# A change to a kernel

A Trainium2 kernel in raw Bass. Each change is traced through the code before it is run; then its result is given, and at the end why.

## The inputs

From the reference program:

~~~python
kernel_name = 'mk_gnn_preln_d1_gnn_r8_3d1fe4'
_drawn_inputs = setup_inputs
def setup_inputs(seed: int=0):
    np.random.seed(seed)
    _w = jnp.asarray
    def _rec_inputs():
        import jax
        import jax.numpy as jnp
        _gk = jax.random.key(seed)
        x = -0.0002117 + 1 * jax.random.normal(jax.random.fold_in(_gk, 1), (12500, 256), jnp.float32)
        src = jax.random.randint(jax.random.fold_in(_gk, 2), (200000,), 0, 12500, jnp.int32)
        dst = jax.random.randint(jax.random.fold_in(_gk, 3), (200000,), 0, 12500, jnp.int32)
        _o = jnp.argsort(dst, stable=True)
        src = src[_o]
        dst = dst[_o]
        return (x, src, dst)
    x, src, dst = _rec_inputs()
    def _L0_gnn_setup():
        import jax, jax.numpy as jnp
        import numpy as np
        N = 12500
        D = 256
        E = 37500
        BN_EPS = 1e-05
        def _batchnorm(x, gamma, beta):
            mean = jnp.mean(x, axis=0)
            var = jnp.var(x, axis=0)
            return (x - mean) * jax.lax.rsqrt(var + BN_EPS) * gamma + beta
        key = jax.random.key(seed)
        ks = jax.random.split(key, 8)
        h = jax.random.normal(ks[0], (N, D), dtype=jnp.float32)
        edge_index = jax.random.randint(ks[1], (2, E), 0, N, dtype=jnp.int64)
        W1 = jax.random.normal(ks[2], (D, 2 * D), dtype=jnp.float32) / np.sqrt(D)
        b1 = jnp.zeros((2 * D,), dtype=jnp.float32)
        g1 = jnp.ones((2 * D,), dtype=jnp.float32)
        bt1 = jnp.zeros((2 * D,), dtype=jnp.float32)
        W2 = jax.random.normal(ks[3], (2 * D, D), dtype=jnp.float32) / np.sqrt(2 * D)
        b2 = jnp.zeros((D,), dtype=jnp.float32)
        g2 = jnp.ones((D,), dtype=jnp.float32)
        bt2 = jnp.zeros((D,), dtype=jnp.float32)
        eps_gin = jnp.zeros((), dtype=jnp.float32)
        return {'h': h, 'edge_index': edge_index, 'W1': W1, 'b1': b1, 'g1': g1, 'bt1': bt1, 'W2': W2, 'b2': b2, 'g2': g2, 'bt2': bt2, 'eps_gin': eps_gin}
    _L0_gnn_all = _L0_gnn_setup()
    _L0_gnn_in = {k: v for k, v in _L0_gnn_all.items() if k in ('W1', 'b1', 'g1', 'bt1', 'W2', 'b2', 'g2', 'bt2', 'eps_gin')}
    del _L0_gnn_all
    return {'x': x, 'src': src, 'dst': dst, 'L0_gnn_W1': _L0_gnn_in['W1'], 'L0_gnn_b1': _L0_gnn_in['b1'], 'L0_gnn_g1': _L0_gnn_in['g1'], 'L0_gnn_bt1': _L0_gnn_in['bt1'], 'L0_gnn_W2': _L0_gnn_in['W2'], 'L0_gnn_b2': _L0_gnn_in['b2'], 'L0_gnn_g2': _L0_gnn_in['g2'], 'L0_gnn_bt2': _L0_gnn_in['bt2'], 'L0_gnn_eps_gin': _L0_gnn_in['eps_gin']}
def setup_inputs(seed=0):
    import zlib
    import numpy as np
    out = dict(_drawn_inputs(seed))
    spreads = {'L0_gnn_b1': (0.0, 0.8),
     'L0_gnn_g1': (1.0, 0.2),
     'L0_gnn_bt1': (0.0, 0.302),
     'L0_gnn_b2': (0.0, 0.8),
     'L0_gnn_g2': (1.0, 0.2),
     'L0_gnn_bt2': (0.0, 0.1)}
    factors = {}
    for name, (base, spread) in spreads.items():
        noise = np.random.default_rng([zlib.crc32(name.encode()), seed]).standard_normal(out[name].shape)
        drawn = base * np.exp(spread * noise) if base else spread * noise
        out[name] = jnp.asarray(drawn.astype(out[name].dtype))
    for name, factor in factors.items():
        out[name] = (out[name] * factor).astype(out[name].dtype)
    return out
~~~

## The kernel

This version passes the check below. Parts that the changes do not touch are left out, as marked.

~~~python
import concourse.bass as bass
from concourse import mybir
from contextlib import ExitStack
P = 128
# ... lines 5 to 15 stand in the diff
BANK = 512
Q = 4
# ... lines 18 to 24 stand in the diff
def build(nc, x, src, dst, W1, b1, g1, bt1, W2, b2, g2, bt2, eps_gin, out):
    f32, i32 = mybir.dt.float32, mybir.dt.int32
    ALU = mybir.AluOpType
    ACT = mybir.ActivationFunctionType
    X = mybir.AxisListType.X
# ... lines 30 to 41 stand in the diff
    REDGE = E % P
# ... lines 43 to 52 stand in the diff
            return ctx.enter_context(nc.sbuf_tensor(name, shape, dt))
        def sem(name):
            return ctx.enter_context(nc.semaphore(name))
        t_dram = nc.dram_tensor("t_T", (NQ, P, FB, QN), f32, kind="Internal").ap()
# ... lines 57 to 64 stand in the diff
        assert TIN_AT >= sum(MAIN[:2])
# ... lines 66 to 90 stand in the diff
        early_ = piece[0]
        first_i = early_[0:SLOTS, 0:P].bitcast(i32)
        first_f = early_[0:SLOTS, P:2 * P]
        row0 = early_[:, 2 * P:3 * P]
        base_f = early_[:, 384:384 + NG]
        sched = early_[:, 384 + NG:384 + 2 * NG].bitcast(i32)
# ... lines 97 to 102 left out
        eps1 = sb("eps1", [P, 1])
        chk = sb("chk", [P, 4])
        flag_f = sb("flag_f", [1, 1])
        flag = sb("flag", [1, 1], i32)
# ... lines 107 to 122 stand in the diff
        x_tail = aggT[:, :, 0:QN]
        rl = [W2s.rearrange("p f d -> p (f d)").rearrange("p (f n) -> p f n", n=QN),
              sb("rl_odd", [P, DB, QN])]
        mv1 = sb("mv1", [P, FB, 2])
        sc1 = sb("sc1", [P, FB])
# ... lines 128 to 133 left out
        ps = ctx.enter_context(nc.psum_tensor("ps", [P, 8, BANK], f32))
        win_ps = [ps[0:W, b, 0:D] for b in (0, 1)]
        winT_ps = ps[:, 2, 0:DB * W].rearrange("p (f w) -> p f w", w=W)
        hT_ps, hT_last = (ps[:, b, 0:D].rearrange("p (f n) -> p f n", n=P) for b in (3, 0))
        t_ps = [ps[:, 4 + m, :] for m in range(FB)]
        tr_ps = [[ps[:, 2 + b, :] for b in (0, 1)], [ps[:, 4 + b, :] for b in (0, 1)]]
        misc_ps = ps[:, 6, :]
# ... lines 141 to 145 left out
        s_ident, s_iota, s_pad, s_zero, s_w = (sem(n) for n in ("s_ident", "s_iota", "s_pad", "s_zero", "s_w"))
        s_apart = sem("s_apart")
        s_first, s_firstf, s_firstT = sem("s_first"), sem("s_firstf"), sem("s_firstT")
        s_tab = [sem("s_tab_src"), sem("s_tab_dst")]
        s_prm, s_par = sem("s_prm"), sem("s_par")
        s_tabf, s_tr, s_trc = ([sem(f"{a}_{b}") for b in ("src", "dst")] for a in ("s_tabf", "s_tr", "s_trc"))
        s_base, s_pre, s_flagT, s_flag = sem("s_base"), sem("s_pre"), sem("s_flagT"), sem("s_flag")
# ... lines 153 to 164 stand in the diff
        s_u, s_c, s_y, s_yst = sem("s_u"), sem("s_c"), sem("s_y"), sem("s_yst")
        s_x = [sem(f"s_x{b}") for b in range(XU)]
        s_o = sem("s_o")
        s_rl, s_oT, s_sum = sem("s_rl"), sem("s_oT"), sem("s_sum")
        NTR = ceil(EB, 4)
        ZP, ZW = NZ // 24, NZ // 32
        ZV = ZP + 12 * ZW
        ZA = [ZV, ZV + NZ // 4, ZV + NZ * 5 // 12, NZ]
# ... lines 173 to 180 stand in the diff
        def over(eng, first, n, body):
            for i in range(min(first, n)):
# ... lines 183 to 186 left out
        def chunks(eng, un, n_full, body, tail):
            rounds = n_full // un
            def round_(r):
                for k in range(un):
                    body(r * un + k, k, r)
            if rounds:
                over(eng, 1, rounds, round_)
            for q in range(rounds * un, n_full):
                body(q, q % un, q // un)
            if TAILN:
                tail(n_full, n_full % un, n_full // un)
# ... lines 198 to 203 left out
        def _(sp):
# ... lines 205 to 220 left out
            for a in (b1, g1, bt1, b2, g2, bt2):
                k = a.shape[0] // P
                sp.dma_start(prm[r:r + k, :], a.rearrange("(r c) -> r c", c=P)).then_inc(s_prm, 16)
                r += k
            sp.dma_start(eps1[:, :], eps_gin.partition_broadcast(P)).then_inc(s_prm, 16)
# ... lines 226 to 234 stand in the diff
                    sp.dma_start(t_dram[q, :, :, :], tb[:, :, :]).then_inc(s_td, 16)
                else:
                    sp.dma_start(t_dram[q, :, :, 0:TAILN], tb_last[:, :, :]).then_inc(s_td, 16)
            def load_x(q, rows_=P):
                k, r = q % XU, q // XU
                if r:
                    sp.wait_ge(s_x[k], 16 * r)
# ... lines 242 to 277 stand in the diff
                            (at_tin, s_u, FB * (last[0] + 1)),
                            (at_u + 2, s_c, last[1] + 1),
                            (at_u, s_c, last[0] + 1)):
                for q in range(m, min(m + 2, NQF)):
                    sp.wait_ge(s, v)
                    load_x(q)
            if TAILN:
                sp.wait_ge(s_rl, DB)
                load_x(NQF, TAILN // 4)
        @block.gpsimd
        def _(pool):
            nc.gpsimd.memset(tab_i[0][:, EB - 1, :], 0).then_inc(s_pad, 1)
            nc.gpsimd.memset(tab_i[1][:, EB - 1, :], N).then_inc(s_pad, 1)
            nc.gpsimd.memset(ident[:, :], 0.0).then_inc(s_ident, 1)
# ... lines 292 to 318 stand in the diff
                nc.gpsimd.iota(g_iota, pattern=[[1, GW]], base=0, channel_multiplier=0,
                               allow_small_or_imprecise_dtypes=True).then_inc(s_iota, 1)
                with pool.Fori(0, TILES) as t:
                    wait_apart(pool, s_gi, t + 1)
# ... lines 323 to 331 stand in the diff
                                    x_place(q, rows_)).then_inc(s_o, 16)
            chunks(pool, XU, NQF, store_out, lambda q, k, r: store_out(q, k, r, TAILN // 4))
            pool.wait_ge(s_o, 16 * NQ)
        @block.vector
        def _(dve):
            V = nc.vector
            def partial_moments(rows_of, stats, s_stats):
                for r, o in zip(rows_of, stats):
                    last = V.bn_stats(o, r)
                last.then_inc(s_stats, 1)
            def moments(stats, mean_var, s_stats, s_mean, v):
                wait_apart(dve, s_stats, v)
                for o, m in zip(stats, mean_var):
                    last = V.bn_aggr(m, o)
                last.then_inc(s_mean, 1)
            def scale_and_shift(mean, std, shift, s_root, s_inv, s_done, v):
                dve.wait_ge(s_root, v)
                V.reciprocal(std, std).then_inc(s_inv, 1)
                dve.wait_ge(s_inv, v)
                V.scalar_tensor_tensor(shift, mean, -1.0, std, ALU.mult, ALU.mult).then_inc(s_done, 1)
            done = [0]
            def own(instruction):
                done[0] += 1
                instruction.then_inc(s_par, 1)
                dve.wait_ge(s_par, done[0])
            def zero_more(at, n):
                return V.tensor_copy(aggT[:, :, ZP + at * ZW:ZP + (at + n) * ZW], aggT[:, :, ZP:ZP + n * ZW])
            own(V.memset(row0, 0.0))
            own(V.memset(row0[0:1, :], 1.0))
            own(V.memset(aggT[:, :, ZP:ZP + ZW], 0.0))
            own(zero_more(1, 1))
# ... lines 363 to 369 stand in the diff
            dve.wait_ge(s_tab[1], TAB_LOADS)
            V.tensor_copy(tab_f[1], tab_i[1]).then_inc(s_tabf[1], 1)
            zero_more(10, 2).then_inc(s_zero, 1)
            for b in range(NTR):
# ... lines 374 to 440 stand in the diff
            dve.wait_ge(s_pre, 2)
            with dve.If(ok < 1):
                dve.wait_ge(s_iota, 3)
                V.memset(g_nb, 0.0).then_inc(s_gd, 1)
                with dve.Fori(0, TILES) as t:
                    own = t * (4 + 2 * NW) + 1
# ... lines 447 to 470 left out
                dve.wait_ge(s_gd, TILES * (4 + 2 * NW) + 1)
            def add_window(w):
                at = dve.value_load(base_i[0:1, w:w + 1], min_val=0, max_val=NT * P)
                dve.wait_ge(s_wT, w + 1)
                if w >= 1:
# ... lines 476 to 538 stand in the diff
            def batch_norm(stats_, mean_var, gT, btT, scale, shift, tmp, blocks, s_own, s_root, s_stats, v):
                dve.wait_ge(s_stats, v)
                for f in range(blocks):
                    last = V.bn_aggr(mean_var[:, f, :], stats_[:, f, :])
                last.then_inc(s_own, 1)
                dve.wait_ge(s_root, 1)
# ... lines 545 to 571 left out
        def _(act):
            S = nc.scalar
            act.preload_act_table(ACT.Sqrt)
            def zero_step(n):
                S.memzero(aggT[:, :, ZA[n]:ZA[n + 1]]).then_inc(s_zero, 1)
            zero_step(0)
            act.wait_ge(s_tab[0], TAB_LOADS)
            S.copy(tab_f[0], tab_i[0]).then_inc(s_tabf[0], 1)
            zero_step(1)
            for b in range(NTR):
# ... lines 582 to 614 stand in the diff
            def t_and_b1(q, m):
                act.wait_ge(s_t, FB * q + m + 1)
                if 1 <= q < NQF:
                    if m == 0:
                        act.wait_ge(s_td, 16 * q)
                    act.wait_ge(s_tst, FB * (q - 1) + m + 1)
# ... lines 621 to 631 stand in the diff
                with act.Fori(0, TILES) as t:
                    act.wait_ge(s_gv, t + 1)
                    S.activation(g_mv[:, 1:2], g_mv[:, 1:2], ACT.Sqrt, bias=LN_EPS).then_inc(s_gq, 1)
# ... lines 635 to 671 stand in the diff
                t_and_b1(NQF, m)
            def batch_root(mean_var, tmp, s_own, s_root):
                act.wait_ge(s_own, 1)
                S.activation(tmp[:, :], mean_var[:, :, 1], ACT.Sqrt, bias=BN_EPS).then_inc(s_root, 1)
            batch_root(mv1, tmp1, s_bn1, s_root1)
            act.wait_ge(s_bn1, 5)
            def relu1(q, k, r, n=QN):
# ... lines 679 to 681 left out
                for f in range(FB):
                    S.activation(u[:, k % 2, f, 0:n], tin[:, k % 2, f, 0:n], ACT.Relu, bias=sh1[:, f:f + 1],
                                 scale=sc1[:, f:f + 1]).then_inc(s_u, 1)
# ... lines 685 to 695 left out
        def _(pe):
# ... lines 697 to 700 left out
            def table(n, banks):
                pe.wait_ge(s_tabf[n], 1)
                for b in banks:
                    if b >= 2:
                        pe.wait_ge(s_trc[n], b - 1)
                    for m in range(min(4, EB - 4 * b)):
                        last = T.transpose(tr_ps[n][b % 2][:, m * P:(m + 1) * P], tab_f[n][:, 4 * b + m, :],
                                           ident[:, :])
                    last.then_inc(s_tr[n], 1)
            table(1, range(NTR))
# ... lines 711 to 728 stand in the diff
                if w >= 1:
                    pe.wait_ge(s_add, w)
# ... lines 731 to 737 stand in the diff
                hT = hT_ps if c < NT - 1 else hT_last
                for f in range(DB):
                    last = T.transpose(hT[:, f, 0:n], hx[0:n, f * P:(f + 1) * P], ident[0:n, 0:n])
                last.then_inc(s_hT, 1)
            def times_W1(q, m):
                if m == 0:
# ... lines 744 to 756 stand in the diff
            T.transpose(flag_ps, chk[:, 3:4], ident[:, :]).then_inc(s_flagT, 1)
            pe.wait_ge(s_flag, 1)
            ok = pe.value_load(flag[0:1, 0:1], min_val=0, max_val=1)
            with pe.If(ok < 1):
                with pe.Fori(0, TILES) as t:
                    wait_apart(pe, s_gh, t + 1)
                    with pe.Fori(0, NW) as w:
                        pe.wait_ge(s_gm, t * NW + w + 1)
                        for f in range(DB):
# ... lines 766 to 798 stand in the diff
                times_W1(NQF, m)
            def keep_warm(n, bank):
                for _ in range(n):
                    T.matmul(ps[:, bank, 0:P], ident[:, :], ident[:, :], start=True, stop=True)
            keep_warm(26, 1)
            def times_W2(q, k, r, n=QN):
                if at_least(q, 2):
                    pe.wait_ge(s_y, q - 1)
                for m in range(DB):
                    for f in range(FB):
                        if m == 0:
                            pe.wait_ge(s_u, FB * q + f + 1)
                        last = T.matmul(c_ps[k % 2][m][:, 0:n], W2s[:, f, m * P:(m + 1) * P], u[:, k % 2, f, 0:n],
# ... lines 812 to 844 left out
~~~

## The check

Each version is built for the chip and then run in the instruction-level simulator with its race detector on. The run must end, and the outputs must be finite and agree with the reference within bounds. A version can fail by a data race, a semaphore race, a deadlock, NaN or inf, wrong values, a read of memory that it has not written, or a refusal by the build. The simulator fills memory that was never written with NaN and refuses most reads of bytes that still belong to an earlier tile. The race detector takes semaphore waits and drains, with what follows from them, as order. Queue order serves between TensorE's matmuls and transposes, except in the row-tile case below; on another engine it does not order a compute instruction's write after an earlier compute instruction's read, whatever the distance. It also counts as data races, when nothing orders them, two engines on one PSUM bank and 32-partition quadrant, reads included; two matmuls from different row tiles of one tiling mode into one bank and quadrant; and two Pool instructions in which different Q7 cores both read or both write the same 16 partitions, the cores being counted from each operand's start partition. A wait on an engine's compute instruction covers its earlier compute instructions. Most reads of SBUF or PSUM bytes last written under another tensor's name are refused, padding included.

## Change 1, to the kernel above

~~~diff
--- before.py
+++ after.py
@@ -5,11 +5,10 @@
 D = 256
 F = 512
 DB, FB = D // P, F // P
-GT = 4
-GI = 4
+GT = 8
 PG = 2
-WT = GT * GI // PG
-SLOTS = GT * GI
+SLOTS = GT * PG
+RG = 4
 W = 96
 HALF = (W - 1) / 2
 LN_EPS = BN_EPS = 1e-5
@@ -18,7 +17,7 @@
 QN = Q * P
 XU = 8
 XW = Q * D
-X_FIRST = 7
+X_FIRST = 4
 X_EARLY = 16
 def ceil(a, b):
     return -(-a // b)
@@ -30,12 +29,11 @@
     N, E = x.shape[0], src.shape[0]
     NI = ceil(E, P * SLOTS)
     NT = ceil(N, P)
-    assert NI == NT and NI >= 4 and N % 4 == 0 and NI * GI <= BANK
+    assert NI == NT and NI >= 4 and N % 4 == 0 and NI * PG <= BANK
     LASTN = N - P * (NT - 1)
     NG, NE = NI * PG, NI * SLOTS
     TILES = ceil(E, P)
-    HALVES = ceil(TILES, GT)
-    assert ceil(TILES, WT) == NG and SLOTS - (NE - TILES) > WT
+    assert ceil(TILES, GT) == NG
     EB = ceil(NE, P)
     FULLB = E // (P * P)
     RROWS = E // P - FULLB * P
@@ -43,10 +41,9 @@
     NZ = NT * P + W
     GW = max(w for w in range(1, BANK + 1) if N % w == 0)
     NW = N // GW
-    LAG = 2
     NQF, NQ = N // QN, ceil(N, QN)
     TAILN = N - NQF * QN
-    assert LAG == 2 and NT % Q == 2 and TAILN == P + LASTN
+    assert NT % Q == 2 and TAILN == P + LASTN
     ctx = ExitStack()
     with ctx:
         def sb(name, shape, dt=f32):
@@ -57,8 +54,9 @@
         aggT = sb("aggT", [P, DB, NZ])
         n_early, n_w1, n_sel = max(FB * NQ * 6, 384 + 2 * NG + P), DB * F, 2 * GT * W
         n_tb, n_zt = FB * QN, DB * QN
-        ONCE = [n_early, n_w1, n_sel, n_tb, n_zt, D, D, 2 * D]
-        MAIN = [X_FIRST * XW, sum(ONCE), 2 * EB * P + NE, (SLOTS + 2 * GT) * D]
+        WORK = 7 * XW
+        ONCE = [n_early, n_w1, n_sel, n_tb, n_zt, D]
+        MAIN = [WORK, sum(ONCE), 2 * EB * P + NE, 3 * GT * D]
         U_AT = X_EARLY * XW
         TIN_AT = U_AT + 2 * FB * QN
         ST2_AT = TIN_AT + 2 * FB * QN
@@ -66,25 +64,29 @@
         assert NQF * XW <= ST2_AT
         arena = sb("arena", [P, max(sum(MAIN), ST2_AT + DB * NQ * 6)])
         work, once, tables, ring = (arena[:, sum(MAIN[:n]):sum(MAIN[:n + 1])] for n in range(4))
-        assert MAIN[0] >= 4 * EB * P and (DB + FB) * TAILN <= EB * P
+        assert WORK >= max(4 * EB * P, 3 * GT * D + 4 * D) and FB * TAILN <= EB * P and n_zt <= EB * P
         u = arena[:, U_AT:TIN_AT].rearrange("p (b f n) -> p b f n", b=2, n=QN)
         tin = arena[:, TIN_AT:ST2_AT].rearrange("p (b f n) -> p b f n", b=2, n=QN)
         st2 = arena[:, ST2_AT:ST2_AT + DB * NQ * 6].rearrange("p (f s) -> p f s", f=DB)
-        rows = ring[:, 0:SLOTS * D].rearrange("p (s d) -> p s d", d=D)
-        hrow = ring[:, SLOTS * D:].rearrange("p (b s d) -> p b s d", b=2, d=D)
+        rows = [a.rearrange("p (k d) -> p k d", d=D) for a in
+                (ring[:, 0:GT * D], ring[:, GT * D:2 * GT * D], work[:, 0:GT * D], work[:, GT * D:2 * GT * D])]
+        hrow = [a.rearrange("p (k d) -> p k d", d=D) for a in
+                (ring[:, 2 * GT * D:3 * GT * D], work[:, 2 * GT * D:3 * GT * D])]
+        after_hrow = [work[:, 3 * GT * D + n * D:3 * GT * D + (n + 1) * D] for n in range(4)]
         tab_i = [work[:, n * EB * P:(n + 1) * EB * P].bitcast(i32).rearrange("p (b e) -> p b e", e=P) for n in (0, 1)]
         tab_f = [work[:, (2 + n) * EB * P:(3 + n) * EB * P].rearrange("p (b e) -> p b e", e=P) for n in (0, 1)]
         piece = [once[:, sum(ONCE[:n]):sum(ONCE[:n + 1])] for n in range(len(ONCE))]
-        g_row, g_h = work[:, 0:D], work[:, D:2 * D]
-        g_sel = work[:, 2 * D:2 * D + GW]
-        g_iota = work[:, 1024:1024 + GW]
-        g_dst = work[:, 1600:1601]
-        g_stat, g_mv, g_nb = work[:, 1610:1616], work[:, 1620:1622], work[:, 1624:1625]
-        g_idx = work[:, 1632:1633].bitcast(i32)
+        spare = piece[3]
+        g_row, g_h = spare[:, 0:D], spare[:, D:2 * D]
+        g_sel = spare[:, 2 * D:2 * D + GW]
+        g_iota = spare[:, 1024:1024 + GW]
+        g_dst = spare[:, 1600:1601]
+        g_stat, g_mv, g_nb = spare[:, 1610:1616], spare[:, 1620:1622], spare[:, 1624:1625]
+        g_idx = spare[:, 1632:1633].bitcast(i32)
         src_i = tables[:, 0:EB * P].bitcast(i32)
         dst_f = tables[:, EB * P:2 * EB * P]
         rel = tables[:, 2 * EB * P:2 * EB * P + NE]
-        rel_g = rel.rearrange("p (g k) -> p g k", k=WT)
+        rel_g = rel.rearrange("p (g k) -> p g k", k=GT)
         idx = sb("idx", [P, SLOTS], i32)
         base_i = sb("base_i", [1, NG], i32)
         sel = piece[2].rearrange("p (b k w) -> p b k w", b=2, w=W)
@@ -107,16 +109,15 @@
         st = sb("st", [P, 2, GT, 6])
         mv = sb("mv", [P, 2, GT, 2])
         nb = sb("nb", [P, 2, GT])
-        xt = piece[5]
+        xt = (piece[5], after_hrow[2])
         xst = sb("xst", [P, 6])
         xmv = sb("xmv", [P, 2])
         xnb = sb("xnb", [P, 1])
-        hx = piece[6]
-        zt = piece[4].rearrange("p (f n) -> p f n", n=QN)
+        hx = after_hrow[3]
+        zt = [a.rearrange("p (f n) -> p f n", n=QN) for a in (piece[4], tables[:, EB * P:EB * P + n_zt])]
         tb = piece[3].rearrange("p (f n) -> p f n", n=QN)
-        zt_last = tables[:, 0:DB * TAILN].rearrange("p (f n) -> p f n", n=TAILN)
-        tb_last = tables[:, DB * TAILN:(DB + FB) * TAILN].rearrange("p (f n) -> p f n", n=TAILN)
-        win_sb = [piece[7][0:W, b * D:(b + 1) * D] for b in (0, 1)]
+        tb_last = tables[:, 0:FB * TAILN].rearrange("p (f n) -> p f n", n=TAILN)
+        win_sb = [a[0:W, :] for a in after_hrow[0:2]]
         W1s = piece[1].rearrange("p (k n) -> p k n", n=F)
         W2s = sb("W2s", [P, FB, D])
         st1 = piece[0][:, 0:FB * NQ * 6].rearrange("p (f s) -> p f s", f=FB)
@@ -153,12 +154,13 @@
         s_gd, s_gi, s_gr, s_gs, s_gh, s_gm, s_gp, s_gv, s_gq, s_gend = (
             sem(n) for n in ("s_gd", "s_gi", "s_gr", "s_gs", "s_gh", "s_gm", "s_gp", "s_gv", "s_gq", "s_gend"))
         s_idx = sem("s_idx")
-        s_rows = [sem(f"s_rows{j}") for j in range(GI)]
+        s_rows = [sem(f"s_rows{r}") for r in range(RG)]
         s_bn, s_mv, s_sd, s_rstd, s_st, s_h, s_sel, s_agg, s_add = (
             sem(n) for n in ("s_bn", "s_mv", "s_sd", "s_rstd", "s_st", "s_h", "s_sel", "s_agg", "s_add"))
+        s_xt = [sem("s_xt_even"), sem("s_xt_odd")]
         s_ev, s_wT = sem("s_ev"), sem("s_wT")
-        s_xt, s_xbn, s_xmv, s_xsd, s_xrs, s_xst, s_hx, s_hT, s_hTc, s_zt, s_t, s_tb, s_tst, s_td = (
-            sem(n) for n in ("s_xt", "s_xbn", "s_xmv", "s_xsd", "s_xrs", "s_xst", "s_hx", "s_hT", "s_hTc", "s_zt",
+        s_xbn, s_xmv, s_xsd, s_xrs, s_xst, s_hx, s_hT, s_hTc, s_zt, s_t, s_tb, s_tst, s_td = (
+            sem(n) for n in ("s_xbn", "s_xmv", "s_xsd", "s_xrs", "s_xst", "s_hx", "s_hT", "s_hTc", "s_zt",
                              "s_t", "s_tb", "s_tst", "s_td"))
         s_bn1, s_bn2, s_root1, s_root2 = sem("s_bn1"), sem("s_bn2"), sem("s_root1"), sem("s_root2")
         s_tin = [sem(f"s_tin{b}") for b in range(2)]
@@ -173,8 +175,8 @@
         def wait_apart(eng, s, value):
             eng.wait_ge(s, value)
             eng.sem_inc(s_apart, 1)
-        def tiles_of(i, j):
-            return GT if not isinstance(i, int) or i < NI - 1 else max(0, min(GT, TILES - (i * GI + j) * GT))
+        def tiles_of(g):
+            return min(GT, TILES - g * GT)
         TAB_LOADS = 16 * (bool(FULLB) + bool(RROWS) + bool(REDGE))
         def at_least(i, least):
             return not isinstance(i, int) or i >= least
@@ -226,9 +228,11 @@
             sp.dma_start(W1s[:, :, :], W1.rearrange("(k p) n -> p k n", p=P)).then_inc(s_w, 16)
             sp.dma_start(W2s[:, :, :], W2.rearrange("(k p) n -> p k n", p=P)).then_inc(s_w, 16)
             def load_node_tile(c, n=P):
-                if at_least(c, 1):
-                    sp.wait_ge(s_hx, c)
-                sp.dma_start(xt[0:n, :], x[bass.ds(c * P, n), :]).then_inc(s_xt, 16)
+                if c == 1:
+                    sp.wait_ge(s_add, 1)
+                if c >= 2:
+                    sp.wait_ge(s_hx, c - 1)
+                sp.dma_start(xt[c % 2][0:n, :], x[bass.ds(c * P, n), :]).then_inc(s_xt[c % 2], 16)
             def store_t(q):
                 sp.wait_ge(s_tb, FB * (q + 1))
                 if q < NQF:
@@ -242,36 +246,33 @@
                 sp.dma_start(x_place(q, rows_),
                              x[q * QN:q * QN + rows_ * 4, :].rearrange("(p b k) d -> p b (k d)", b=2, k=2)
                              ).then_inc(s_x[k], 16)
-            load_node_tile(0)
-            for c in range(1, NT - 1):
-                load_node_tile(c)
-                if c >= Q + LAG and c % Q == LAG:
-                    store_t((c - Q - LAG) // Q)
-            load_node_tile(NT - 1, LASTN)
-            for q in range(min(X_FIRST, NQF)):
-                load_x(q)
+            for c in range(NT):
+                load_node_tile(c, P if c < NT - 1 else LASTN)
+                if c > 2 * Q and c % Q == 1:
+                    store_t((c - 2 * Q - 1) // Q)
             def load_t(q, k, r, n=QN):
                 if at_least(q, 2):
                     sp.wait_ge(s_u, FB * (q - 1))
                 sp.dma_start(tin[:, k % 2, :, 0:n],
                              t_dram[bass.ds(q, 1), :, :, 0:n].rearrange("c p f n -> p (c f) n")
                              ).then_inc(s_tin[k % 2], 16)
-            sp.wait_ge(s_agg, HALVES)
+            sp.wait_ge(s_add, NG)
             sp.wait_ge(s_td, 16 * (NQF - 1))
             ahead = min(2, NQF - 1)
             for q in range(ahead):
                 load_t(q, q, 0)
+            for q in range(X_FIRST):
+                load_x(q)
             store_t(NQF - 1)
             store_t(NQF)
             sp.wait_ge(s_td, 16 * NQ)
             sp.wait_ge(s_bn1, 5)
-            def load_both(q, k, r):
-                if at_least(q, ahead):
-                    load_t(q, k, r)
-                if isinstance(q, int):
-                    for m in range(X_FIRST + 2 * q, min(X_FIRST + 2 * q + 2, X_EARLY, NQF)):
-                        load_x(m)
-            chunks(sp, 8, NQF, load_both, lambda q, k, r: load_t(q, k, r, TAILN))
+            for q in range(NQF):
+                if q >= ahead:
+                    load_t(q, q, 0)
+                if X_FIRST + q < min(X_EARLY, NQF):
+                    load_x(X_FIRST + q)
+            load_t(NQF, NQF, 0, TAILN)
             last = [NQ - 1 - (NQ - 1 - b) % 2 for b in (0, 1)]
             at_u, at_tin = U_AT // XW, TIN_AT // XW
             for m, s, v in ((at_tin + 2, s_u, FB * (last[1] + 1)),
@@ -292,27 +293,27 @@
             pool.wait_ge(s_ident, 1)
             nc.gpsimd.affine_select(out=ident[:, :], in_=ident[:, :], compare_op=ALU.not_equal, fill=1.0, base=0,
                                     pattern=[[-1, P]], channel_multiplier=1).then_inc(s_ident, 1)
-            nc.gpsimd.iota(sched, pattern=[[P, NI], [0, PG]], base=P * (1 - LAG),
+            nc.gpsimd.iota(sched, pattern=[[P, NI], [0, PG]], base=-P,
                            channel_multiplier=0).then_inc(s_iota, 1)
             nc.gpsimd.iota(iota_w[:, :], pattern=[[1, W]], base=0, channel_multiplier=0,
                            allow_small_or_imprecise_dtypes=True).then_inc(s_iota, 1)
             nc.gpsimd.memset(aggT[:, :, 0:ZP], 0.0).then_inc(s_zero, 1)
-            def gather(i):
-                for j in range(GI):
-                    g = i * GI + j
-                    tiles = tiles_of(i, j)
-                    if not tiles:
-                        continue
-                    if at_least(i, 1):
-                        pool.wait_ge(s_h, g - GI + 1)
-                    wait_apart(pool, s_idx, g + 1)
-                    for k in range(tiles):
-                        s = j * GT + k
-                        nc.gpsimd.indirect_dma_start(
-                            out=rows[:, s, :], out_offset=None, in_=x[:, :],
-                            in_offset=bass.IndirectOffsetOnAxis(ap=idx[:, s:s + 1], axis=0)).then_inc(s_rows[j], 16)
-            gather(0)
-            gather(1)
+            def gather(g):
+                if g == 0:
+                    wait_apart(pool, s_idx, 1)
+                if g == PG:
+                    pool.wait_ge(s_trc[1], NTR)
+                    wait_apart(pool, s_trc[0], NTR)
+                if g >= RG:
+                    wait_apart(pool, s_h, g - RG + 1)
+                for k in range(tiles_of(g)):
+                    t = g * GT + k
+                    at = idx[:, t:t + 1] if g < PG else src_i[:, t:t + 1]
+                    nc.gpsimd.indirect_dma_start(
+                        out=rows[g % RG][:, k, :], out_offset=None, in_=x[:, :],
+                        in_offset=bass.IndirectOffsetOnAxis(ap=at, axis=0)).then_inc(s_rows[g % RG], 16)
+            for g in range(RG):
+                gather(g)
             pool.wait_ge(s_flag, 1)
             ok = pool.value_load(flag[0:1, 0:1], min_val=0, max_val=1)
             with pool.If(ok < 1):
@@ -323,9 +324,8 @@
                     nc.gpsimd.indirect_dma_start(
                         out=g_row, out_offset=None, in_=x[:, :],
                         in_offset=bass.IndirectOffsetOnAxis(ap=g_idx, axis=0)).then_inc(s_gr, 16)
-            for i in range(2, NI - 1):
-                gather(i)
-            gather(NI - 1)
+            for g in range(RG, NG):
+                gather(g)
             def store_out(q, k, r, rows_=P):
                 pool.wait_ge(s_sum, q + 1)
                 nc.gpsimd.dma_start(out[bass.ds(q * QN, rows_ * 4), :].rearrange("(p b k) d -> p b (k d)", b=2, k=2),
@@ -363,7 +363,7 @@
             dve.wait_ge(s_first, 16)
             V.tensor_copy(first_f, first_i).then_inc(s_firstf, 1)
             dve.wait_ge(s_firstT, 1)
-            V.tensor_copy(idx[:, :], misc_ps[:, 0:SLOTS]).then_inc(s_idx, GI)
+            V.tensor_copy(idx[:, :], misc_ps[:, 0:SLOTS]).then_inc(s_idx, 1)
             own(zero_more(2, 2))
             own(zero_more(4, 4))
             zero_more(8, 2).then_inc(s_zero, 1)
@@ -374,67 +374,55 @@
                 w = min(4, EB - 4 * b) * P
                 dve.wait_ge(s_tr[1], b + 1)
                 V.tensor_copy(dst_f[:, 4 * b * P:4 * b * P + w], tr_ps[1][b % 2][:, 0:w]).then_inc(s_trc[1], 1)
-            def statistics(i, j):
-                dve.wait_ge(s_rows[j], 64 * i + 16 * tiles_of(i, j))
-                partial_moments([rows[:, j * GT + k, :] for k in range(GT)], [st[:, j % 2, k, :] for k in range(GT)],
+            def statistics(g):
+                n, v = tiles_of(g), g // RG * GT + tiles_of(g)
+                dve.wait_ge(s_rows[g % RG], 16 * v)
+                partial_moments([rows[g % RG][:, k, :] for k in range(n)], [st[:, g % 2, k, :] for k in range(n)],
                                 s_bn)
-            def mean_and_var(i, j):
-                g, r = i * GI + j, j % 2
-                if at_least(g, 2):
+            def mean_and_var(g):
+                if g >= 2:
                     dve.wait_ge(s_h, g - 1)
-                moments([st[:, r, k, :] for k in range(GT)], [mv[:, r, k, :] for k in range(GT)], s_bn, s_mv, g + 1)
-            def scale(i, j):
-                r = j % 2
-                scale_and_shift(mv[:, r, :, 0], mv[:, r, :, 1], nb[:, r, :], s_sd, s_rstd, s_st, i * GI + j + 1)
-            def selection(i, j):
-                g = i * GI + j
+                n = tiles_of(g)
+                moments([st[:, g % 2, k, :] for k in range(n)], [mv[:, g % 2, k, :] for k in range(n)], s_bn, s_mv,
+                        g + 1)
+            def one_over(std, s_root, s_inv, v):
+                dve.wait_ge(s_root, v)
+                V.reciprocal(std, std).then_inc(s_inv, 1)
+            def shift_of(mean, std, shift, s_inv, s_done, v):
+                dve.wait_ge(s_inv, v)
+                V.scalar_tensor_tensor(shift, mean, -1.0, std, ALU.mult, ALU.mult).then_inc(s_done, 1)
+            def inverse(g):
+                one_over(mv[:, g % 2, :, 1], s_sd, s_rstd, g + 1)
+            def shift(g):
+                shift_of(mv[:, g % 2, :, 0], mv[:, g % 2, :, 1], nb[:, g % 2, :], s_rstd, s_st, g + 1)
+            def selection(g):
                 if g >= 2:
                     dve.wait_ge(s_agg, g - 1)
-                V.tensor_tensor(sel[:, j % 2, :, :],
-                                rel[:, bass.ds(g * GT, GT)].unsqueeze(2).to_broadcast([P, GT, W]),
+                V.tensor_tensor(sel[:, g % 2, :, :],
+                                rel[:, g * GT:(g + 1) * GT].unsqueeze(2).to_broadcast([P, GT, W]),
                                 iota_w[:, :].unsqueeze(1).to_broadcast([P, GT, W]), ALU.is_equal).then_inc(s_sel, 1)
-            def next_rows(i, j):
-                V.tensor_copy(idx[:, j * GT:(j + 1) * GT],
-                              src_i[:, bass.ds((i + 1) * SLOTS + j * GT, GT)]).then_inc(s_idx, 1)
-            statistics(0, 0)
-            mean_and_var(0, 0)
+            statistics(0)
+            mean_and_var(0)
             dve.wait_ge(s_base, 1)
             own(V.tensor_scalar(base_f, misc_ps[:, 0:NG], HALF, None, ALU.add))
             dve.wait_ge(s_iota, 2)
-            own(V.tensor_tensor(rel_g, dst_f[:, 0:NE].rearrange("p (g k) -> p g k", k=WT),
-                                base_f.unsqueeze(2).to_broadcast([P, NG, WT]), ALU.subtract))
-            scale(0, 0)
-            dve.wait_ge(s_trc[0], NTR)
-            next_rows(0, 0)
+            own(V.tensor_tensor(rel_g, dst_f[:, 0:NE].rearrange("p (g k) -> p g k", k=GT),
+                                base_f.unsqueeze(2).to_broadcast([P, NG, GT]), ALU.subtract))
             own(V.tensor_scalar(iota_w[:, :], iota_w[:, :], -HALF, None, ALU.add))
-            selection(0, 0)
-            statistics(0, 1)
-            mean_and_var(0, 1)
+            selection(0)
             own(V.tensor_tensor(base_f, base_f, sched, ALU.subtract))
-            scale(0, 1)
-            next_rows(0, 1)
-            selection(0, 1)
-            statistics(0, 2)
-            mean_and_var(0, 2)
             own(V.tensor_reduce(chk[:, 0:1], rel, X, ALU.max, apply_absolute_value=True))
             own(V.tensor_reduce(chk[:, 1:2], base_f, X, ALU.min))
             own(V.tensor_scalar(chk[:, 2:3], chk[:, 0:1], -1.0, 2 * HALF, ALU.mult, ALU.add))
             V.tensor_reduce(chk[:, 3:4], chk[:, 1:3], X, ALU.min).then_inc(s_pre, 1)
-            scale(0, 2)
-            next_rows(0, 2)
-            selection(0, 2)
-            statistics(0, 3)
-            mean_and_var(0, 3)
+            statistics(1)
             dve.wait_ge(s_flagT, 2)
             own(V.tensor_reduce(flag_f[:, :], flag_ps, X, ALU.min))
             V.tensor_scalar(flag[:, :], flag_f[:, :], HALF, None, ALU.is_ge).then_inc(s_flag, 1)
             V.tensor_copy(prmT[:, :], prm_ps).then_inc(s_par, 1)
             V.tensor_scalar(eps1[:, :], eps1[:, :], 1.0, None, ALU.add).then_inc(s_par, 1)
             dve.wait_ge(s_par, done[0] + 2)
-            scale(0, 3)
-            next_rows(0, 3)
             V.tensor_copy(base_i[:, :], misc_ps[0:1, 0:NG]).then_inc(s_pre, 1)
-            selection(0, 3)
             dve.wait_ge(s_flag, 1)
             ok = dve.value_load(flag[0:1, 0:1], min_val=0, max_val=1)
             dve.wait_ge(s_zero, 6)
@@ -476,63 +464,68 @@
                     dve.wait_ge(s_add, w)
                 z = aggT[:, :, bass.ds(at, W)]
                 V.tensor_tensor(z, z, winT_ps, ALU.add).then_inc(s_add, 1)
-            def statistics_node_tile(c, n=P):
-                dve.wait_ge(s_xt, 16 * c + 16)
-                partial_moments([xt[0:n, :]], [xst[0:n, :]], s_xbn)
-            def mean_and_var_node_tile(c, n=P):
+            def rows_of_node_tile(c):
+                return P if c < NT - 1 else LASTN
+            def statistics_node_tile(c):
+                n = rows_of_node_tile(c)
+                dve.wait_ge(s_xt[c % 2], 16 * (c // 2) + 16)
+                partial_moments([xt[c % 2][0:n, :]], [xst[0:n, :]], s_xbn)
+            def mean_and_var_node_tile(c):
+                n = rows_of_node_tile(c)
+                if c >= 1:
+                    dve.wait_ge(s_hx, c)
                 moments([xst[0:n, :]], [xmv[0:n, :]], s_xbn, s_xmv, c + 1)
-            def scale_node_tile(c, n=P):
-                scale_and_shift(xmv[0:n, 0:1], xmv[0:n, 1:2], xnb[0:n, :], s_xsd, s_xrs, s_xst, c + 1)
-            def z_tile(c, added, n=P):
+            def inverse_node_tile(c):
+                n = rows_of_node_tile(c)
+                one_over(xmv[0:n, 1:2], s_xsd, s_xrs, c + 1)
+            def shift_node_tile(c):
+                n = rows_of_node_tile(c)
+                shift_of(xmv[0:n, 0:1], xmv[0:n, 1:2], xnb[0:n, :], s_xrs, s_xst, c + 1)
+            def z_tile(c):
+                n, q, at = rows_of_node_tile(c), c // Q, c % Q * P
                 dve.wait_ge(s_hT, c + 1)
-                dve.wait_ge(s_add, added)
-                if c % Q == 0 and Q <= c < NQF * Q:
-                    dve.wait_ge(s_t, FB * (c // Q))
-                at = (c % Q) * P
-                z, hT = zt if c < NQF * Q else zt_last, hT_ps if c < NT - 1 else hT_last
-                V.scalar_tensor_tensor(z[:, :, at:at + n], hT[:, :, 0:n], eps1[:, 0:1],
+                dve.wait_ge(s_add, min(PG * (c + 2), NG))
+                if q >= 2 and c % Q == 0:
+                    dve.wait_ge(s_t, FB * (q - 1))
+                hT = hT_ps if c < NT - 1 else hT_last
+                V.scalar_tensor_tensor(zt[q % 2][:, :, at:at + n], hT[:, :, 0:n], eps1[:, 0:1],
                                        aggT[:, :, c * P:c * P + n], ALU.mult, ALU.add).then_inc(s_zt, 1)
             def t_stats(q, m):
                 dve.wait_ge(s_tb, FB * q + m + 1)
                 t = tb if q < NQF else tb_last
                 V.bn_stats(st1[:, m, q * 6:q * 6 + 6], t[:, m, :]).then_inc(s_tst, 1)
-            def iteration(i):
-                a, c = i - LAG + 1, i - LAG
-                q = (i - LAG) // Q - 1
-                for j in range(GI):
-                    if not tiles_of(i, j):
-                        continue
-                    statistics(i, j)
-                    if j == 0:
-                        statistics_node_tile(a)
-                    mean_and_var(i, j)
-                    if j == 0:
-                        mean_and_var_node_tile(a)
-                    selection(i, j)
-                    if i < NI - 1:
-                        next_rows(i, j)
-                    scale(i, j)
-                    if j == 0:
-                        scale_node_tile(a)
-                    if j == 1:
-                        add_window(PG * i - 1)
-                        if c >= 0:
-                            z_tile(c, PG * i)
-                    if j == 3:
-                        add_window(PG * i)
-                    if q >= 0 and c % Q == 0:
-                        for m in ((0,), (1, 2), (3,), ())[j]:
-                            t_stats(q, m)
-            add_window(0)
-            for i in range(1, NI):
-                iteration(i)
-            statistics_node_tile(NT - 1, LASTN)
-            mean_and_var_node_tile(NT - 1, LASTN)
+            def step(g):
+                if 2 <= g < NG:
+                    statistics(g)
+                if g % 2 == 0:
+                    statistics_node_tile(g // 2 - 1)
+                if g >= 3:
+                    add_window(g - 3)
+                inverse(g - 1)
+                if g % 2 == 1 and g >= 3:
+                    inverse_node_tile((g - 3) // 2)
+                if g < NG:
+                    selection(g)
+                shift(g - 1)
+                if g % 2 == 1 and g >= 3:
+                    shift_node_tile((g - 3) // 2)
+                if g < NG:
+                    mean_and_var(g)
+                if g % 2 == 0:
+                    mean_and_var_node_tile(g // 2 - 1)
+                    if g >= 6:
+                        z_tile((g - 6) // 2)
+                q, m = divmod(g - 2 * PG * Q + 1, PG * Q)
+                if q >= 0 and m < FB:
+                    t_stats(q, m)
+            for g in range(1, NG + 1):
+                step(g)
+            inverse_node_tile(NT - 1)
+            shift_node_tile(NT - 1)
             add_window(NG - 2)
-            scale_node_tile(NT - 1, LASTN)
             add_window(NG - 1)
-            z_tile(NT - 2, NG)
-            z_tile(NT - 1, NG, LASTN)
+            z_tile(NT - 2)
+            z_tile(NT - 1)
             for q in (NQF - 1, NQF):
                 for m in range(FB):
                     t_stats(q, m)
@@ -582,33 +575,38 @@
                 w = min(4, EB - 4 * b) * P
                 act.wait_ge(s_tr[0], b + 1)
                 S.copy(src_i[:, 4 * b * P:4 * b * P + w], tr_ps[0][b % 2][:, 0:w]).then_inc(s_trc[0], 1)
-            def root(i, j):
-                act.wait_ge(s_mv, i * GI + j + 1)
-                var = mv[:, j % 2, :, 1]
+            def root(g):
+                act.wait_ge(s_mv, g + 1)
+                var = mv[:, g % 2, :, 1]
                 S.activation(var, var, ACT.Sqrt, bias=LN_EPS).then_inc(s_sd, 1)
-            def root_node_tile(c, n=P):
+            def rows_of_node_tile(c):
+                return P if c < NT - 1 else LASTN
+            def root_node_tile(c):
+                n = rows_of_node_tile(c)
                 act.wait_ge(s_xmv, c + 1)
                 S.activation(xmv[0:n, 1:2], xmv[0:n, 1:2], ACT.Sqrt, bias=LN_EPS).then_inc(s_xsd, 1)
-            def normalise(i, j):
-                g, r = i * GI + j, j % 2
+            def normalise(g):
                 act.wait_ge(s_st, g + 1)
-                if at_least(g, 2):
+                if g >= 2:
                     act.wait_ge(s_agg, g - 1)
-                for k in range(GT):
-                    last = S.activation(hrow[:, r, k, :], rows[:, j * GT + k, :], ACT.Relu,
-                                        bias=nb[:, r, k:k + 1], scale=mv[:, r, k, 1:2])
+                for k in range(tiles_of(g)):
+                    last = S.activation(hrow[g % 2][:, k, :], rows[g % RG][:, k, :], ACT.Relu,
+                                        bias=nb[:, g % 2, k:k + 1], scale=mv[:, g % 2, k, 1:2])
                 last.then_inc(s_h, 1)
-            def norm_node_tile(c, n=P):
+            def norm_node_tile(c):
+                n = rows_of_node_tile(c)
                 act.wait_ge(s_xst, c + 1)
-                if at_least(c, 1):
+                if c >= 1:
                     act.wait_ge(s_hT, c)
-                S.activation(hx[0:n, :], xt[0:n, :], ACT.Relu, bias=xnb[0:n, :], scale=xmv[0:n, 1:2]).then_inc(s_hx, 1)
-            def keep_hT(c, n=P):
+                S.activation(hx[0:n, :], xt[c % 2][0:n, :], ACT.Relu, bias=xnb[0:n, :], scale=xmv[0:n, 1:2]
+                             ).then_inc(s_hx, 1)
+            def keep_hT(c):
+                n = rows_of_node_tile(c)
                 act.wait_ge(s_zt, c + 1)
                 hT = hT_ps if c < NT - 1 else hT_last
                 S.copy(aggT[:, :, c * P:c * P + n], hT[:, :, 0:n]).then_inc(s_hTc, 1)
             def keep_window(w):
-                act.wait_ge(s_agg, min(GI // PG * (w + 1), HALVES))
+                act.wait_ge(s_agg, w + 1)
                 if w >= 2:
                     act.wait_ge(s_wT, w - 1)
                 S.copy(win_sb[w % 2], win_ps[w % 2]).then_inc(s_ev, 1)
@@ -621,11 +619,8 @@
                 t, n = (tb, QN) if q < NQF else (tb_last, TAILN)
                 S.activation(t[:, m, :], t_ps[m][:, 0:n], ACT.Identity, bias=b1T[:, m:m + 1], scale=1.0
                              ).then_inc(s_tb, 1)
-            for j in range(GI):
-                root(0, j)
-                if j == 2:
-                    zero_step(2)
-                normalise(0, j)
+            root(0)
+            zero_step(2)
             act.wait_ge(s_flag, 1)
             ok = act.value_load(flag[0:1, 0:1], min_val=0, max_val=1)
             with act.If(ok < 1):
@@ -635,37 +630,28 @@
                     act.wait_ge(s_gs, t + 1)
                     S.activation(g_h, g_row, ACT.Relu, bias=g_nb, scale=g_mv[:, 1:2]).then_inc(s_gh, 1)
                 act.wait_ge(s_gend, 1)
-            def iteration(i):
-                a, c = i - LAG + 1, i - LAG
-                q = (i - LAG) // Q - 1
-                for j in range(GI):
-                    if not tiles_of(i, j):
-                        continue
-                    root(i, j)
-                    if j == 0:
-                        root_node_tile(a)
-                    normalise(i, j)
-                    if j == 0:
-                        norm_node_tile(a)
-                        keep_window(PG * i - 1)
-                    if q >= 0 and c % Q == 0:
-                        for m in ((1, 2), (3,), (), ())[j]:
-                            t_and_b1(q, m)
-                    if j == 2:
-                        if c >= 0:
-                            keep_hT(c)
-                        keep_window(PG * i)
-                    if j == 3 and c >= 0 and c % Q == Q - 1:
-                        t_and_b1(c // Q, 0)
-            keep_window(0)
-            for i in range(1, NI):
-                iteration(i)
+            def step(g):
+                if g >= 2:
+                    keep_window(g - 2)
+                normalise(g - 1)
+                if g < NG:
+                    root(g)
+                if g % 2 == 0:
+                    root_node_tile(g // 2 - 1)
+                    if g >= 6:
+                        keep_hT((g - 6) // 2)
+                elif g >= 3:
+                    norm_node_tile((g - 3) // 2)
+                q, m = divmod(g - 2 * PG * Q + 2, PG * Q)
+                if q >= 0 and m < FB:
+                    t_and_b1(q, m)
+            for g in range(1, NG + 1):
+                step(g)
             keep_window(NG - 1)
-            root_node_tile(NT - 1, LASTN)
-            norm_node_tile(NT - 1, LASTN)
+            norm_node_tile(NT - 1)
             t_and_b1(NQF - 1, 0)
             keep_hT(NT - 2)
-            keep_hT(NT - 1, LASTN)
+            keep_hT(NT - 1)
             for m in range(1, FB):
                 t_and_b1(NQF - 1, m)
             for m in range(FB):
@@ -711,18 +697,17 @@
             table(0, range(1))
             pe.wait_ge(s_trc[1], NTR)
             pe.wait_ge(s_par, 2)
-            T.matmul(misc_ps[:, 0:NG], row0, dst_f[:, 0:NE:WT], start=True, stop=True).then_inc(s_base, 1)
+            T.matmul(misc_ps[:, 0:NG], row0, dst_f[:, 0:NE:GT], start=True, stop=True).then_inc(s_base, 1)
             table(0, range(1, NTR))
-            def aggregate(i, j):
-                g, w, r = i * GI + j, i * PG + j // 2, j % 2
-                if r == 0 and w >= 2:
-                    pe.wait_ge(s_ev, w - 1)
+            def aggregate(g):
+                if g >= 2:
+                    pe.wait_ge(s_ev, g - 1)
                 pe.wait_ge(s_sel, g + 1)
                 pe.wait_ge(s_h, g + 1)
-                ends = r == 1 or g == HALVES - 1
-                for k in range(GT):
-                    last = T.matmul(win_ps[w % 2], sel[:, r, k, :], hrow[:, r, k, :],
-                                    start=r == 0 and k == 0, stop=ends and k == GT - 1)
+                n = tiles_of(g)
+                for k in range(n):
+                    last = T.matmul(win_ps[g % 2], sel[:, g % 2, k, :], hrow[g % 2][:, k, :],
+                                    start=k == 0, stop=k == n - 1)
                 last.then_inc(s_agg, 1)
             def transpose_window(w):
                 pe.wait_ge(s_ev, w + 1)
@@ -731,7 +716,8 @@
                 for f in range(DB):
                     last = T.transpose(winT_ps[:, f, :], win_sb[w % 2][:, f * P:(f + 1) * P], ident[0:W, 0:W])
                 last.then_inc(s_wT, 1)
-            def transpose_h(c, n=P):
+            def transpose_h(c):
+                n = P if c < NT - 1 else LASTN
                 pe.wait_ge(s_hx, c + 1)
                 if 1 <= c < NT - 1:
                     pe.wait_ge(s_hTc, c)
@@ -744,13 +730,11 @@
                     pe.wait_ge(s_zt, min(Q * (q + 1), NT))
                 if q >= 1:
                     pe.wait_ge(s_tb, FB * (q - 1) + m + 1)
-                z, n = (zt, QN) if q < NQF else (zt_last, TAILN)
+                n = QN if q < NQF else TAILN
                 for k in range(DB):
-                    last = T.matmul(t_ps[m][:, 0:n], W1s[:, k, m * P:(m + 1) * P], z[:, k, :],
+                    last = T.matmul(t_ps[m][:, 0:n], W1s[:, k, m * P:(m + 1) * P], zt[q % 2][:, k, 0:n],
                                     start=k == 0, stop=k == DB - 1)
                 last.then_inc(s_t, 1)
-            aggregate(0, 0)
-            aggregate(0, 1)
             pe.wait_ge(s_prm, 16 * 7)
             T.transpose(prm_ps, prm[:, :], ident[0:18, 0:18]).then_inc(s_flagT, 1)
             pe.wait_ge(s_pre, 1)
@@ -766,33 +750,22 @@
                             last = T.matmul(g_ps[:, f, 0:GW], g_h[:, f * P:(f + 1) * P], g_sel, start=True, stop=True)
                         last.then_inc(s_gp, 1)
                 pe.wait_ge(s_gend, 1)
-            def iteration(i):
-                c = i - LAG
-                for j in range(GI):
-                    if not tiles_of(i, j):
-                        continue
-                    if c >= 0 and j == 0:
-                        transpose_h(c)
-                    aggregate(i, j)
-                    if j == 0:
-                        transpose_window(PG * i - 1)
-                        if c >= Q and c % Q == 0:
-                            times_W1(c // Q - 1, 3)
-                    if j == 2:
-                        transpose_window(PG * i)
-                    if c >= 0 and c % Q == Q - 1 and i < NI - 1:
-                        for m in ((), (), (0,), (1, 2))[j]:
-                            times_W1(c // Q, m)
+            def step(g):
+                if g % 2 == 1 and g >= 5:
+                    transpose_h((g - 5) // 2)
+                if g >= 2:
+                    transpose_window(g - 2)
+                aggregate(g - 1)
+                q, m = divmod(g - 2 * PG * Q + 3, PG * Q)
+                if q >= 0 and m < FB:
+                    times_W1(q, m)
             pe.wait_ge(s_w, 32)
-            aggregate(0, 2)
-            transpose_window(0)
-            aggregate(0, 3)
-            for i in range(1, NI):
-                iteration(i)
+            for g in range(1, NG + 1):
+                step(g)
+            times_W1(NQF - 1, 0)
             transpose_h(NT - 2)
-            times_W1(NQF - 1, 0)
             transpose_window(NG - 1)
-            transpose_h(NT - 1, LASTN)
+            transpose_h(NT - 1)
             for m in range(1, FB):
                 times_W1(NQF - 1, m)
             for m in range(FB):
~~~

### Trace

1. Hunks in order.
   - GT=8, PG=2, SLOTS=16, RG=4, X_FIRST=4. GI, WT, HALVES and LAG go.
   - Arena: WORK, ONCE and MAIN change. `rows` has four slots (two in ring, two in work), `hrow` two. `after_hrow` holds win_sb, odd xt and hx. Fallback scratch moves to piece[3]. zt is doubled, its odd half over dst_f; tb_last moves.
   - Semaphores: s_rows[4], s_xt[2].
   - SP: load_node_tile, store_t timing, load_x/load_t order.
   - Pool: gather by group, index from idx or src_i.
   - DVE, ACT, PE: a `step(g)` pipeline. PE loses aggregate(0,0) and (0,1) before the prm transpose.

2. Constants. N=12500 and E=200000 give NI=NT=98, LASTN=84, NG=196, NE=1568, TILES=1563, EB=13, NTR=4, NQF=24, TAILN=212. `ceil(TILES, GT) == NG` gives 196. tiles_of(195)=3. `NT % Q == 2` holds.

3. Space in words. WORK=7168, against 6656 and 6144+1024=7168. ONCE is 904+1024+1536+2048+1024+256=6792. Tables 4896, ring 6144, total 25000. The old split also gives 25000. ST2 ends at 24876. FB*TAILN=848 and n_zt=1024 fit 1664. The arena does not grow.

4. Do the new slots overwrite live tables? tab_i occupies work 0:3328, tab_f[0] 3328:4992, tab_f[1] 4992:6656. rows[2] and rows[3] cover 0:4096. Gather(2) first waits `s_trc[1], NTR` and `s_trc[0], NTR`, after both transposes; the latter also covers src_i's writer. hrow[1] is 4096:6144. Normalise(1) follows ACT's own waits on s_tr[0] and an s_st wait that carries DVE's s_tr[1] waits. win_sb is 6144:6656, written by ACT after the same waits. Odd xt and hx start at 6656, beyond tab_f. All are views of one tensor, `arena`.

5. Gather counts. Groups 0 and 1 use idx columns 0..15, written once before s_idx 1. Group 4 waits s_h>=1, so normalise(0) has read slot 0. The next use of one s_rows semaphore starts only after the previous one was consumed, so no partial increments mix. Group 195 waits 16*(48*8+3)=6192: 387 tiles of 16, which matches.

6. Same-engine write after read on DVE. st[g%2] is rewritten by statistics(g) after bn_aggr(g-2). Step g-1 ran inverse(g-2), waiting s_sd>=g-1, and ACT's root came after s_mv g-1. That orders it. xst: inverse_node_tile(c-1) in step 2c+1 precedes statistics_node_tile(c) in step 2c+2. mv and nb are covered by `dve.wait_ge(s_h, g - 1)`; xmv and xnb by `s_hx, c`.

7. Partial last group: inverse(195) and root(195) span eight columns, three of them fresh. Columns 3..7 hold group 193's finite inverse deviations; a root and a reciprocal keep them finite. Normalise and aggregate use only n=3, with stop at k==2.

8. Does the pipeline deadlock? First trips: step 1 has DVE inverse(0), selection(1), shift(0), mean_and_var(1). ACT normalise(0) waits s_st 1 and PE aggregate(0) waits s_h 1. Step 2: ACT keep_window(0) releases PE transpose_window(0). Step 3: DVE add_window(0) releases SP's xt[1] load, needed in DVE step 4. Middle, step 21: DVE add_window(18) needs PE step 20; inverse(20) needs ACT root(20) of step 20; selection(21) waits s_agg>=20, PE step 20. PE transpose_h(8) waits hx 9 (ACT step 19) and hTc 8 (ACT step 20). ACT norm_node_tile(9) then needs that transpose, the first item of PE step 21. Every dependency points backwards or to an item not waiting in return.

9. W1 stage. PE times_W1(0,0) is at step 13, `s_zt` 4 arriving in DVE step 12. ACT drains it from step 14, DVE reads from 15. ACT t_and_b1(1,0) at step 22 needs s_td 16: SP's store_t(0) follows load 9, which waits s_hx 8 from ACT step 17. No cycle. zt[0] is reused at c=8 after s_t>=4; at c=96 after s_t>=92, matching times_W1(22). zt[1] is first written at c=4, when dst_f has had its last reads: PE's matmul behind s_base, DVE's own `rel` behind own().

10. Last trip, g=196: statistics_node_tile(97), add_window(193), z_tile(95) with s_add>=194, exactly reached. PE then has times_W1(23,0) with s_zt 96, transpose_h(96) with hTc 96, transpose_window(195) with s_add 195 from DVE's add_window(194), and transpose_h(97) into bank 0. Bank 0's last window, 194, was copied before s_ev 196. ACT norm_node_tile(97) waits s_hT 97, which precedes. It drains.

11. Is a window still added to a tile already consumed? The check keeps base >= 128*(w//2)-128. z_tile(c) waits 2(c+2) adds, and later windows start at 128(c+1). Old windows also held eight tiles, so the same ranges apply.

12. Output phase. `s_add, NG` covers every aggregate, hence the ring under tin. load_x 0..3 take work 0:4096, dead rows. x4..x15 come after `s_bn1, 5` and `s_td, 16 * NQ`; they may cover hrow[1], win_sb, hx, tb_last and zt[1], whose readers feed bn1. load_t(24,24,0) uses tin[0], as 24%2=0. load_x(8) waits s_x[0] 16, from load_x(0). src_i under tb_last was last read by gathers finished before s_h 196.

13. Removed order on PE. The old aggregate(0,0) waited s_sel and s_h, so `T.transpose(prm_ps, ...)` followed DVE's reading of misc_ps into base_f. Now it waits only `s_prm`. Would they meet in bank 6? misc_ps is `ps[:, 6, :]`; the lines defining prm_ps and flag_ps are left out. Two engines on one bank and quadrant collide, as the Trainium skill's PSUM page states, so a bank 6 placement would race. Bank 7 is unused by everything printed at this stage, and there DVE reads only after `s_flagT, 2`. The question stays open.

14. The fallback scratch in spare ends at word 1633 of 2048 and is free of tb until ACT step 14. Flag order: DVE produces s_flag without needing normalise(0), so moving it past the branch closes no cycle.

15. Weighing: printed lines show no fault in counts, slots or order. The riskiest printed access is gather(2) and (3) over the tables, closed by `wait_apart(pool, s_trc[0], NTR)` beside the s_trc[1] wait. The residual risk is the prm transpose's unseen bank, a data race if it is bank 6. The forecast is a pass.

Verdict before the run: it passes the check (chance of passing: 73 in 100).

### Result

The version passed the check. It also gave the right result on a Trainium2 chip.

## Why change 1 passed

A near version failed with a semaphore race:

~~~text
SemaphoreRace: SP (I-73) increments semaphore 149:s_xt from 32 to 48 and is not ordered after DVE (I-6025)'s wait for it >= 32, which can be met by SP (I-71) (incremented it to 32) and also by this update: on hardware the wait may pass after either.
~~~

From that version to this one:

~~~diff
--- before.py
+++ after.py
@@ -158,7 +158,8 @@
         s_bn, s_mv, s_sd, s_rstd, s_st, s_h, s_sel, s_agg, s_add = (
             sem(n) for n in ("s_bn", "s_mv", "s_sd", "s_rstd", "s_st", "s_h", "s_sel", "s_agg", "s_add"))
+        s_xt = [sem("s_xt_even"), sem("s_xt_odd")]
         s_ev, s_wT = sem("s_ev"), sem("s_wT")
-        s_xt, s_xbn, s_xmv, s_xsd, s_xrs, s_xst, s_hx, s_hT, s_hTc, s_zt, s_t, s_tb, s_tst, s_td = (
-            sem(n) for n in ("s_xt", "s_xbn", "s_xmv", "s_xsd", "s_xrs", "s_xst", "s_hx", "s_hT", "s_hTc", "s_zt",
+        s_xbn, s_xmv, s_xsd, s_xrs, s_xst, s_hx, s_hT, s_hTc, s_zt, s_t, s_tb, s_tst, s_td = (
+            sem(n) for n in ("s_xbn", "s_xmv", "s_xsd", "s_xrs", "s_xst", "s_hx", "s_hT", "s_hTc", "s_zt",
                              "s_t", "s_tb", "s_tst", "s_td"))
         s_bn1, s_bn2, s_root1, s_root2 = sem("s_bn1"), sem("s_bn2"), sem("s_root1"), sem("s_root2")
@@ -232,5 +233,5 @@
                 if c >= 2:
                     sp.wait_ge(s_hx, c - 1)
-                sp.dma_start(xt[c % 2][0:n, :], x[bass.ds(c * P, n), :]).then_inc(s_xt, 16)
+                sp.dma_start(xt[c % 2][0:n, :], x[bass.ds(c * P, n), :]).then_inc(s_xt[c % 2], 16)
             def store_t(q):
                 sp.wait_ge(s_tb, FB * (q + 1))
@@ -267,11 +268,10 @@
             sp.wait_ge(s_td, 16 * NQ)
             sp.wait_ge(s_bn1, 5)
-            def load_both(q, k, r):
-                if at_least(q, ahead):
-                    load_t(q, k, r)
-                if isinstance(q, int):
-                    for m in range(X_FIRST + q, min(X_FIRST + q + 1, X_EARLY, NQF)):
-                        load_x(m)
-            chunks(sp, 8, NQF, load_both, lambda q, k, r: load_t(q, k, r, TAILN))
+            for q in range(NQF):
+                if q >= ahead:
+                    load_t(q, q, 0)
+                if X_FIRST + q < min(X_EARLY, NQF):
+                    load_x(X_FIRST + q)
+            load_t(NQF, NQF, 0, TAILN)
             last = [NQ - 1 - (NQ - 1 - b) % 2 for b in (0, 1)]
             at_u, at_tin = U_AT // XW, TIN_AT // XW
@@ -469,5 +469,5 @@
             def statistics_node_tile(c):
                 n = rows_of_node_tile(c)
-                dve.wait_ge(s_xt, 16 * c + 16)
+                dve.wait_ge(s_xt[c % 2], 16 * (c // 2) + 16)
                 partial_moments([xt[c % 2][0:n, :]], [xst[0:n, :]], s_xbn)
             def mean_and_var_node_tile(c):
~~~

The change puts two node-tile loads in flight. `load_node_tile(c)` waits only `sp.wait_ge(s_hx, c - 1)`, so load 2 may start once tile 0 is normalised, while DVE may still be waiting for load 1.

The near version put both loads on one semaphore: `.then_inc(s_xt, 16)` against `dve.wait_ge(s_xt, 16 * c + 16)`. For c=1 the wait is for 32. The message names SP I-71 raising `s_xt` to 32 and SP I-73 raising it from 32 to 48, unordered with DVE I-6025's wait. Each load adds 16, so these are loads 1 and 2. The rule: another update that can meet a wait must be ordered after it, or after the increments that the wait counted; load 2 waits for neither. The Trainium skill's DMA page gives the chip side: two DMAs in flight on one semaphore can mix partial increments, so each in-flight slot needs its own.

The line that holds here is `.then_inc(s_xt[c % 2], 16)`, with `dve.wait_ge(s_xt[c % 2], 16 * (c // 2) + 16)`. Load c shares its semaphore with load c-2, and `s_hx` >= c-1 means tile c-2 is normalised. That needs its `s_xst`, which follows DVE's statistics and therefore DVE's wait on that load.

The diff also replaces `load_both` under `chunks` with a plain loop. That part does not touch `s_xt` and is no part of this fault. It bears on x loads 12 to 15: `chunks` peels one round of eight, and if later rounds pass a `q` that is not an int, the near version's `isinstance(q, int)` guard skips those loads. The message does not report this.

The former kernel had one `xt` and waited `sp.wait_ge(s_hx, c)`, so one load was in flight.

The trace in hindsight. The forecast was right. The deciding check is missing, though: step 5 asks whether increments mix on `s_rows` but never asks it of `s_xt`. Step 8 follows the xt[1] load only for deadlock, and step 15 names gather(2) and (3) as the riskiest access.

Recounted and holding: 6192 for group 195, 25000 words, `times_W1(0, 0)` at step 13, `t_and_b1(1, 0)` at step 22, and `s_add` 194 for `z_tile(95)`.

Step 13 rested on the left-out definitions of `prm_ps` and `flag_ps`. The pass, with the race detector on, settles that doubt for the checker: no bank conflict was reported there. It does not show which bank they use.

To carry over. When a load is double-buffered by loosening its issue wait, check each completion semaphore for a second DMA in flight: the next increment of that same semaphore must be ordered after the consumer's wait for the previous one, or after the increments that this wait counted.
